# A change to a kernel

A Trainium2 kernel in raw Bass. Each change is traced through the code before it is run; then its result is given, and at the end why.

## The inputs

From the reference program:

~~~python
kernel_name = 'mk_decoder_preln_d1_seqx_r4_866df9'
~~~

The reference program's inputs, by name, type and shape:

~~~text
x: float32 [16, 256, 256]
ctx_1024: float32 [16, 256, 256]
L0_attn_ln1_w: float32 [256]
L0_attn_Wq: float32 [256, 256]
L0_attn_Wk: float32 [256, 256]
L0_attn_Wv: float32 [256, 256]
L0_attn_rel_bias: float32 [32, 16]
L0_attn_scale: float32 [16]
L0_attn_Wo: float32 [256, 256]
L0_attn_ln2_w: float32 [256]
L0_attn_W1: float32 [256, 1024]
L0_attn_W2: float32 [1024, 256]
L0_xattn_Wq: float32 [256, 256]
L0_xattn_Wk: float32 [256, 256]
L0_xattn_Wv: float32 [256, 256]
L0_xattn_Wo: float32 [256, 256]
L0_xattn_lambda_param: float32 []
L0_xattn_ln1_g: float32 [256]
L0_xattn_ln1_b: float32 [256]
L0_xattn_ln2_g: float32 [256]
L0_xattn_ln2_b: float32 [256]
L0_xattn_ffn_w1: float32 [256, 1024]
L0_xattn_ffn_b1: float32 [1024]
L0_xattn_ffn_w2: float32 [1024, 256]
L0_xattn_ffn_b2: float32 [256]
L0_ffn_scale: float32 [256]
L0_ffn_centroids: float32 [8, 256]
L0_ffn_up_w: float32 [8, 256, 1024]
L0_ffn_down_w: float32 [8, 512, 256]
~~~

## The kernel

This version passes the check below. Parts that the changes do not touch are left out, as marked.

~~~python
from contextlib import ExitStack
import numpy as np
import concourse.bass as bass
import concourse.mybir as mybir
F32 = mybir.dt.float32
F32R = mybir.dt.float32r
F16 = mybir.dt.float16
BF16 = mybir.dt.bfloat16
I32 = mybir.dt.int32
U32 = mybir.dt.uint32
ALU = mybir.AluOpType
ACT = mybir.ActivationFunctionType
AX_X = mybir.AxisListType.X
P = 128
B, S, D = 16, 256, 256
T = S // P
C = D // P
H0, D0 = 16, 16
H1, D1 = 8, 32
HID = 1024
J = HID // P
E = 8
EH = 512
EJ = EH // P
BUCKETS = 32
NT = B * T
TILES_MAX = NT + E - 1
SHARED = 23040
QUARTERS = 4
ROUTE_IN_TILE = 25
ROUTE_EXPERTS = ROUTE_IN_TILE + QUARTERS + 3
ROUTE_ALL = ROUTE_EXPERTS + 6
RN_STEPS = 15
SCOLS = S + P + 1
GROUP = 4
TOP_BANKS = (3, 7)
COPIES = P // H0
NPA, NPB = 8, 6
def a_s(*heads):
    return ("score", "A", heads)
def b_s(*heads):
    return ("score", "B", heads)
PLAN = [a_s(0, 1), a_s(2, 3), ("lengths", "C", 0), ("out", "D", 0), ("out", "D", 1), ("rows", "C", 0)]
# ... lines 44 to 47 left out
def _banks():
    out = []
    def add(banks, jobs):
        out.extend((job, banks[n % len(banks)]) for n, job in enumerate(jobs))
    out += [("A.xn", 0), ("B.ctx", 1), ("D.q", 2), ("A.qk0", 4), ("A.qk1", 5), ("B.k", 2), ("B.x", 1), ("A.v", 6)]
    out += [("B.q_", 3), ("D.h0", 7), ("B.m0", 1), ("B.m1", 2), ("B.m2", 3), ("B.m3", 0), ("B.v", 7), ("B.m4", 1)]
    out += [("B.m5", 2), ("D.h1", 4), ("B.m6", 0), ("B.m7", 1), ("D.h2", 5), ("A.q0", 3), ("A.k0", 0), ("A.q1", 1)]
    out += [("A.k1", 2), ("D.h3", 4), ("B.max", 6)]
    of = {("A", 0): 4, ("A", 2): 7, ("B", 0): 6, ("B", 1): 4}
    scores = 0
    for what, st, n in PLAN:
        if what == "score":
            for head in n:
                out.append((f"{st}.s{head}", (1, 2, 3, 0)[scores % 4]))
                scores += 1
        if what == "weigh" and (st, n) in of:
            out.append((f"{st}.o{n // 2 if st == 'A' else n}", of[st, n]))
        if what == "distances":
            out.append(("C.dist", 7))
        if what == "rows":
            out.append(("C.xn", 7))
        if (what, n) == ("out", 0):
            out.append(("D.out", 5))
    add((7, 6), ["A.wo", "B.wo"])
    add((0,), ["A.z"])
    add((1, 2, 3, 0), [f"A.h{n}" for n in range(4)])
    add((4,), ["A.out"])
    return out
UNSIGNALLED = ("A.o0", "A.o1", "B.o0", "B.o1")
BANKS, BANK_OF = {}, {}
for _job, _bank in _banks():
    BANK_OF[_job] = _bank
    BANKS.setdefault(_bank, []).append(_job)
SPLIT = ("w01", "w02",)
SPLIT_FROM = 3
PHASES = [(0, 1, "P"), (1, 1, "PA"), (2, 1, "PAB"), (3, 1, "PABD"), (4, B - 4, "PABDC"), (B, 1, "ABDC"),
          (B + 1, 1, "BDC"), (B + 2, 1, "DC"), (B + 3, 1, "C")]
class Turn:
    def __init__(self, phase, k):
        self.first, self.count, self.stages = PHASES[phase]
        self.phase, self.k = phase, k
    def batch(self, stage):
        return self.k + (self.first - "PABDC".index(stage))
    def _before(self, job, counted):
        bank = [j for j in BANKS[BANK_OF[job]] if counted(j)]
        before = sum(n * sum(j[0] in st for j in bank) for _, n, st in PHASES[:self.phase])
        mine = [j for j in bank if j[0] in self.stages]
        return self.k * len(mine) + (before + mine.index(job))
    def used(self, job):
        return self._before(job, lambda j: True)
    def signalled(self, job):
        return self._before(job, lambda j: j not in UNSIGNALLED)
def build(nc, d):
    ctx = ExitStack()
    with ctx:
        _build(nc, d, ctx)
def _build(nc, d, ctx):
    def sem(name):
        return ctx.enter_context(nc.semaphore(name))
    def sbuf(stack, name, shape, dt=F32):
        return stack.enter_context(nc.sbuf_tensor(name, shape, dt))
    LONE = (mybir.EngineType.Pool, mybir.EngineType.SP)
    s_passed = {e: sem(f"waits_passed_{n}") for n, e in enumerate(LONE + (mybir.EngineType.DVE,))}
    def wait(eng, s, value, lone=False):
        if isinstance(value, int):
            if value > 0:
                eng.wait_ge(s, value)
            return
        eng.wait_ge(s, value)
        if lone or eng.engine in LONE:
            eng.sem_inc(s_passed[eng.engine], 1)
    toep = nc.dram_tensor("toep", (H0, P, 3 * P), F32, kind="Internal")
    rows_x = nc.dram_tensor("rows_x", (B * S, D), F32, kind="Internal")
    rows_skip = nc.dram_tensor("rows_skip", (B * S, D), F32, kind="Internal")
    hi_of = {name: nc.dram_tensor(f"rounded_{name}", (P, C * HID), F32, kind="Internal") for name in SPLIT}
    low_of = {name: nc.dram_tensor(f"low_{name}", (P, C * HID), F32, kind="Internal") for name in SPLIT}
    bank = [ctx.enter_context(nc.psum_tensor(f"bank{n}", [P, 512], F32)) for n in range(8)]
    bank_full = [sem(f"bank_full{n}") for n in range(8)]
    bank_free = [sem(f"bank_free{n}") for n in range(8)]
    def claim(pe, turn, job):
        wait(pe, bank_free[BANK_OF[job]], turn.used(job))
        return bank[BANK_OF[job]]
    def full(eng, turn, job):
        wait(eng, bank_full[BANK_OF[job]], turn.signalled(job) + 1)
        return bank[BANK_OF[job]]
    def taken(eng, turn, job, lone=False):
        wait(eng, bank_free[BANK_OF[job]], turn.used(job) + 1, lone)
    def f_sem(job):
        return bank_full[BANK_OF[job]]
    def e_sem(job):
        return bank_free[BANK_OF[job]]
# ... lines 139 to 165 left out
        def carve(name, shape, dt=F32):
            n = int(np.prod(shape[1:]))
            place[name] = at[0]
            words = n if dt not in (F16, BF16) else n // 2
            start = at[0]
            at[0] += -(-words // 8) * 8
            assert at[0] <= SHARED, f"{name} finds no room"
            view = shared[0:shape[0], start:start + words]
            if dt != F32:
                view = view.bitcast(dt)
            dims = "abcd"[:len(shape) - 1]
            return view.rearrange(f"p ({' '.join(dims)}) -> p {' '.join(dims)}", **dict(zip(dims, shape[1:])))
# ... lines 178 to 183 left out
    w11 = p1("w11", [P, C, HID])
# ... lines 185 to 203 left out
    b_zT = p1("b_zT", [P, C, S])
# ... lines 205 to 231 left out
    def doubles(stack, sizes, wanted):
        made, at = {}, 0
        for name, words in sizes:
            if name not in wanted:
                sbuf(stack, f"under_{name}", [P, words])
                continue
            alias, shape = wanted[name]
            made[alias] = sbuf(stack, alias, shape, F32R)
            if words > C * HID and name != "made0":
                sbuf(stack, f"above_{name}", [P, words - int(np.prod(shape[1:]))])
        return made
# ... lines 243 to 250 left out
    w11_hi, w11_low, d_qT_hi, d_qT_low, a_hT_low = (r1[n] for n in (
        "w11_hi", "w11_low", "d_qT_hi", "d_qT_low", "a_hT_low"))
# ... lines 253 to 255 left out
    def in_a(name, shape, dt=F32):
        words = int(np.prod(shape[1:])) // (2 if dt == F16 else 1)
        in_pa.append((name, words))
        return sbuf(pa, name, shape, dt)
# ... lines 260 to 262 left out
    w01 = in_a("w01", [P, C, HID])
    w02 = in_a("w02", [P, J, D])
# ... lines 265 to 289 left out
    flat_h = a_hT[:].rearrange("p j s -> p (j s)")
    def flat(ap):
        return ap.rearrange("p a b -> p (a b)")
    s_hi, s_low, s_round = (sem(n) for n in (
        "weights_rounded_aside", "weights_low_parts_made", "weights_rounded"))
    s_low_out, s_low_in = ({name: sem(f"low_part_of_{name}_{way}") for name in SPLIT} for way in ("out", "in"))
# ... lines 296 to 302 left out
    PER_BATCH = {
# ... lines 304 to 312 left out
    sig = {name: sem(name) for name in PER_BATCH}
    def after(eng, name, batch, n=None, lone=False):
        per = PER_BATCH[name]
        wait(eng, sig[name], batch * per + (per if n is None else n), lone)
    s_toep, s_tp, s_bd, s_bmax, s_eb, s_cent, s_lam, s_pe_setup, s_sc = map(sem, (
        "toeplitz_written", "toeplitz_read", "bias_by_distance", "bias_prefix_max", "eb_made",
        "centroid_norms", "lambda_chain", "pe_setup", "qscale_made"))
    def bc(ap, n):
        return ap.unsqueeze(len(ap.shape)).to_broadcast(list(ap.shape) + [n])
    def over_t(ap):
        return ap.unsqueeze(1).to_broadcast([P, T, D])
    def tok(t):
        return slice(t * P, (t + 1) * P)
    block = ctx.enter_context(nc.Block())
    ctx.enter_context(nc.allow_non_contiguous_dma(reason="a few vectors laid over partitions, once"))
    def w_view(ap):
        return ap.rearrange("(c p) n -> p c n", p=P)
    def on_all(ap):
        return ap.rearrange("(o n) -> o n", o=1).to_broadcast([P, ap.shape[0]])
    bias_loads = [(onehot, d["bucket_onehot"]), (relb[:], d["L0_attn_rel_bias"])]
# ... lines 333 to 356 left out
    BIAS_LOADED, ALL_LOADED, QK_LOADED, V_LOADED, A_LOADED, LATER_LOADED = (
        16 * len(loads) for loads in (bias_loads, setup_loads, qk_loads, v_loads, a_loads, later_loads))
    CONSTS = 9
# ... lines 360 to 362 left out
    def of_batch(tiles, b):
        one = tiles[b:b + 1] if isinstance(b, int) else tiles[bass.ds(b, 1)]
        return one.rearrange("o p t n -> (o p) t n")
    def each(eng, body, skip=0):
        for phase, (_, count, _) in list(enumerate(PHASES))[skip:]:
            if count == 1:
                body(Turn(phase, 0))
            else:
                with eng.Fori(0, count) as k:
                    body(Turn(phase, k))
# ... lines 373 to 382 left out
    weight_hi = {"w01": w01_hi, "w02": w02_hi, "w11": w11_hi}
# ... lines 384 to 424 left out
    BY_TILE = {"m_loaded": 16, "m_skip": 16, "m_row": 1, "m_x": 1, "m_xT": 1, "m_up": 1, "m_silu": 1,
               "m_h": 1, "m_ht": 1, "m_hT": 1, "m_down": 1, "m_out": 1, "m_stored": 16}
    mig = [{name: sem(f"{name}{u}") for name in BY_TILE} for u in range(2)]
    def after_tile(eng, name, k, u, n=1):
        wait(eng, mig[u][name], (k + n) * BY_TILE[name])
    def phase1_over(eng):
        after(eng, "c_expert", B - 1)
        after(eng, "c_rows", B - 1)
        after(eng, "c_stored", B - 1)
    PAIRS = (TILES_MAX - 1) // 2
    H_BANK, DOWN_BANK = (6, 2), (7, 4)
    def tile_steps(eng, body):
        body(0, 2, 2, 2)
        with eng.Fori(0, PAIRS - 3) as k:
            body(k + 1, 2, 2, 2)
        body(PAIRS - 2, 2, 2, TILES_MAX - 2 * PAIRS)
        body(PAIRS - 1, 2, TILES_MAX - 2 * PAIRS, 0)
        if TILES_MAX > 2 * PAIRS:
            body(PAIRS, 1, 0, 0)
    @block.sync
    def _(sp):
# ... lines 446 to 452 left out
        sp.wait_ge(s_bd, 2)
        by_row = toep.ap().rearrange("h (g i) m -> (h g) i m", g=COPIES)
        sp.dma_start(by_row, bd.unsqueeze(1).to_broadcast([P, P // COPIES, 3 * P])).then_inc(s_toep, 16)
        sp.wait_ge(s_toep, 16)
        for half, loaded in enumerate((s_tp, s_tp2)):
            for t in range(T):
                shifted = bass.AP(tensor=toep, offset=half * 8 * 3 * P * P + P + (T - 1 - t) * P,
                                  ap=[[3 * P - 1, P], [3 * P * P, 8], [1, P]])
                sp.dma_start(eb[:, 8 * half:8 * half + 8, tok(t)], shifted).then_inc(loaded, 16)
        for dst, src in a_loads:
            sp.dma_start(dst, src).then_inc(s_a_loaded, 16)
        for dst, src in later_loads:
            sp.dma_start(dst, src).then_inc(s_later, 16)
        def load_experts():
            after(sp, "b_xl", B - 1)
            for e in range(E):
                sp.dma_start(up[:, e], w_view(d["L0_ffn_up_w"][e])).then_inc(s_wmoe, 16)
                sp.dma_start(down[:, e], w_view(d["L0_ffn_down_w"][e])).then_inc(s_wmoe, 16)
        def turn(it):
            if it.first == B + 1:
                load_experts()
            if "P" in it.stages and it.first > 0:
                b = it.batch("P")
                after(sp, "a_xl", b - 1)
                after(sp, "a_kept", b - 1)
                sp.dma_start(x_in[:], of_batch(x_tiles, b)).then_inc(sig["a_loaded"], 16)
            if "A" in it.stages:
                if "B" in it.stages:
                    taken(sp, it, "B.ctx")
                sp.dma_start(c_in[:], of_batch(ctx_tiles, it.batch("A"))).then_inc(sig["b_loaded"], 16)
            if it.first == SPLIT_FROM - 1:
                for n, name in enumerate(SPLIT):
                    sp.wait_ge(s_hi, n + 1)
                    sp.dma_start(hi_of[name].ap(), made_low[n % 2].bitcast(F32)).then_inc(s_hi_out[name], 16)
                    sp.wait_ge(s_low, n + 1)
                    sp.dma_start(low_of[name].ap(), made_low[n % 2].bitcast(F32)).then_inc(s_low_out[name], 16)
                for name in SPLIT:
                    sp.wait_ge(s_low_out[name], 16)
            if it.first == SPLIT_FROM:
                full(sp, Turn(SPLIT_FROM - 1, 0), "A.out")
                for name in SPLIT:
                    sp.dma_start(flat(weight_hi[name][:]).bitcast(F32), hi_of[name].ap()).then_inc(s_round, 16)
            if "C" in it.stages:
                b = it.batch("C")
                after(sp, "c_rows", b)
                sp.dma_start(of_batch(x_rows, b), c_rows[:, :, 0:D]).then_inc(sig["c_stored"], 16)
                sp.dma_start(of_batch(skip_rows, b), c_rows[:, :, D:]).then_inc(sig["c_stored"], 16)
            if "A" in it.stages and it.first >= SPLIT_FROM:
                full(sp, it, f"A.s{H0 - 1}")
                sp.dma_start(flat(w01_low[:]).bitcast(F32), low_of["w01"].ap()).then_inc(s_low_in["w01"], 16)
                after(sp, "a_p_used", it.batch("A"))
                sp.dma_start(flat(w02_low[:]).bitcast(F32), low_of["w02"].ap()).then_inc(s_low_in["w02"], 16)
        each(sp, turn)
    @block.scalar
    def _(act):
        copy = nc.scalar.copy
        for dst, src in v_loads:
            nc.scalar.dma_start(dst, src).then_inc(s_v, 16)
        act.wait_ge(s_setup_dma, ALL_LOADED)
        nc.scalar.activation(lam[:, 1:2], lam[:, 0:1], ACT.Exp, scale=-1.0).then_inc(s_lam, 1)
        def copy_tops(rounds):
            for n in rounds:
                act.wait_ge(s_top_full, n + 1)
                pair = bias_max[n // 4][:, 2 * (n % 4):2 * (n % 4) + 2]
                copy(pair, bank[TOP_BANKS[n % 2]][:].rearrange("p (h s) -> p h s", s=S)).then_inc(s_top, 1)
        copy_tops(range(4))
        def bias_exp():
            for q in range(H0 // GROUP):
                act.wait_ge(s_eb, 2 * q + 2)
                part = eb[:, GROUP * q:GROUP * q + GROUP, 0:S + P]
                nc.scalar.activation(part, part, ACT.Exp).then_inc(s_exp, 1)
        def round_aside(which):
            for n in which:
                if n == 0:
                    act.wait_ge(s_w, 4 * C + 3)
                if n == 2:
                    act.wait_ge(s_low_out[SPLIT[0]], 16)
                copy(made_low[n % 2], flat(weight[SPLIT[n]][:])).then_inc(s_hi, 1)
        def evacuate(it, job, dst, view=None):
            src = full(act, it, job)[:]
            copy(dst, src if view is None else view(src)).then_inc(e_sem(job), 1)
        def turn(it):
            A, Bb, Dd, Cc = (st in it.stages for st in "ABDC")
            a, b, dd, c = (it.batch(st) for st in "ABDC")
            def scaled_rows():
                after(act, "c_norms", c)
                for t in range(T):
                    after(act, "c_xs", c, t + 1)
                    nc.scalar.activation(c_rows[:, t, 0:D], c_rows[:, t, 0:D], ACT.Copy, scale=c_sc[:, 6, t:t + 1]
                                         ).then_inc(sig["c_rows"], 1)
            if it.first == SPLIT_FROM:
                for name in SPLIT:
                    act.wait_ge(s_low_out[name], 16)
            if A:
                evacuate(it, "A.xn", a_xnT[:].rearrange("p c s -> p (c s)"))
            if Bb:
                evacuate(it, "B.ctx", b_ctxT[:].rearrange("p c s -> p (c s)"))
            if Dd:
                evacuate(it, "D.q", b_zT[:].rearrange("p c s -> p (c s)"))
            if A:
                for t in range(T):
                    ps = full(act, it, f"A.qk{t}")
                    nc.scalar.activation(a_sq[:, t], ps[:], ACT.Square).then_inc(sig["a_squares"], 1)
            if A:
                if it.first == 1:
                    copy_tops(range(4, 8))
            def high(job, dst):
                ps = full(act, it, job)
                copy(dst[:].rearrange("p c s -> p (c s)"), ps[:]).then_inc(sig["b_hi"], 1)
            if Bb:
                high("B.k", b_kh)
                evacuate(it, "B.x", b_xT[:].rearrange("p c s -> p (c s)"))
            if Bb:
                high("B.q_", b_qh)
            def hidden(n):
                ps = full(act, it, f"D.h{n}")
                nc.scalar.activation(b_hT[:, 2 * n], ps[:, 0:S], ACT.Relu, bias=b11[:, 2 * n:2 * n + 1])
                nc.scalar.activation(b_hT[:, 2 * n + 1], ps[:, S:], ACT.Relu,
                                     bias=b11[:, 2 * n + 1:2 * n + 2]).then_inc(e_sem(f"D.h{n}"), 1)
            if Dd:
                hidden(0)
            if it.first == SPLIT_FROM - 1:
                round_aside((0,))
            if A:
                for t in range(T):
# ... lines 578 to 590 left out
            if A:
                if not isinstance(a, int) or a > 0:
                    after(act, "b_mv", a - 1)
                copy(x_keep[:], x_in[:]).then_inc(sig["a_kept"], 1)
                if it.first == 1:
                    bias_exp()
# ... lines 597 to 616 left out
            if Bb:
                if Dd:
                    after(act, "x1_kept2", dd)
                copy(x1_keep[:], x1[:]).then_inc(sig["x1_kept"], 1)
            for what, st, n in PLAN:
                if st not in it.stages:
# ... lines 623 to 630 left out
                for head in n if what == "score" else ():
                    ps = full(act, it, f"{st}.s{head}")
                    if st == "A":
                        after(act, "a_p_used", a, head // GROUP + 1 - NPA // GROUP)
                        nc.scalar.activation(a_p[:, head % NPA], ps[:, 0:SCOLS],
                                             ACT.Exp).then_inc(e_sem(f"A.s{head}"), 1)
                    else:
                        before = b * (H1 // GROUP) + ((head - NPB) // GROUP + 1 if head >= NPB else 0)
                        wait(act, sig["b_p_used"], before)
                        nc.scalar.activation(b_p[:, head % NPB].rearrange("p t s -> p (t s)"), ps[:],
                                             ACT.Exp).then_inc(e_sem(f"B.s{head}"), 1)
            if A and it.first >= SPLIT_FROM:
                copy(flat(a_zT_hi[:]), full(act, it, "A.z")[:]).then_inc(sig["a_zhi"], 1)
            elif A:
                evacuate(it, "A.z", a_xnT[:].rearrange("p c s -> p (c s)"))
            if A:
                taken(act, it, "A.wo")
                for t in range(T):
                    nc.scalar.activation(a_sq[:, t, 0:D], a_xl[:, t], ACT.Square,
                                         accum_out=a_ms[:, t:t + 1]).then_inc(sig["a_ms"], 1)
                for n in range(4):
                    ps = full(act, it, f"A.h{n}")
                    dst = flat(a_hT[:, 2 * n:2 * n + 2])
                    if it.first >= SPLIT_FROM:
                        nc.scalar.activation(flat(a_hT_hi[:, 2 * n:2 * n + 2]), ps[:], ACT.Relu).then_inc(sig["a_hhi"], 1)
                    else:
                        nc.scalar.activation(dst, ps[:], ACT.Relu).then_inc(e_sem(f"A.h{n}"), 1)
            if "P" in it.stages:
                p = it.batch("P")
                after(act, "a_norms", p)
                if A:
                    taken(act, it, "A.z")
                    after(act, "a_xy", a)
                for t in range(T):
                    nc.scalar.activation(a_xl[:, t], x_in[:, t], ACT.Identity, scale=a_sc[:, 1, t:t + 1],
                                         bias=a_sc[:, 7, t:t + 1]).then_inc(sig["a_xl"], 1)
        each(act, turn)
        act.wait_ge(s_iota, 8)
        act.wait_ge(s_route, ROUTE_IN_TILE)
        nc.scalar.activation(number[:, :, 1], in_tile[:], ACT.Copy, scale=io_p[:, 0:1]).then_inc(s_numbered, 1)
        def transposed(k, u):
            after_tile(act, "m_x", k, u)
            copy(m_xT[:, u].rearrange("p c s -> p (c s)"), bank[u][:, 0:C * P]).then_inc(mig[u]["m_xT"], 1)
        def step(k, n, nxt, nxt2):
            for u in range(n):
                after_tile(act, "m_up", k, u)
                nc.scalar.activation(m_sg[:, u], bank[3 + 2 * u][:], ACT.Silu).then_inc(mig[u]["m_silu"], 1)
                after_tile(act, "m_ht", k, u)
                copy(m_hT[:, u].rearrange("p j s -> p (j s)"), bank[H_BANK[u]][:]).then_inc(mig[u]["m_hT"], 1)
            for u in range(nxt):
                transposed(k + 1, u)
# ... lines 682 to 687 left out
        def const(ins):
            ins.then_inc(s_const, 1)
            done[0] += 1
# ... lines 691 to 715 left out
        def power(out, in_, name):
            pool.tensor_tensor(out, in_, mhalf[:, 0:out.shape[-1]], ALU.pow).then_inc(sig[name], 1)
# ... lines 718 to 742 left out
        def layer(mv, rs, name, batch, eps):
            pool.tensor_scalar(rs[:, 0], mv[:, :, 1], eps, None, ALU.add).then_inc(sig[name], 1)
            after(pool, name, batch, 1)
            power(rs[:, 1], rs[:, 0], name)
        def turn(it):
            A, Bb, Dd, Cc = (st in it.stages for st in "ABDC")
            a, b, dd, c = (it.batch(st) for st in "ABDC")
            if A:
                for t in range(T):
                    after(pool, "a_hi", a, 2 * t + 2)
                    hat = a_hat[:, t].rearrange("p (h d) -> p h d", d=D0)
                    for slot in (2, 3):
                        ins = pool.tensor_tensor(a_split[:, t, H0:, slot, :], hat[:, H0:], a_split[:, t, H0:, 0, :],
                                                 ALU.subtract)
                    ins.then_inc(sig["a_lo_k"], 1)
                if Dd:
                    after(pool, "a_lo_q", a)
            if Dd:
                if Cc:
                    after(pool, "c_stats", c)
                after(pool, "b_q", dd)
                pool.tensor_tensor(d_q[:], b_q[:], over_t(vecs[:, G1]), ALU.mult).then_inc(sig["b_qb2"], 1)
                after(pool, "b_qb2", dd, 1)
                pool.tensor_tensor(d_q[:], d_q[:], over_t(vecs[:, B1]), ALU.add).then_inc(sig["b_qb2"], 1)
                if Cc:
                    after(pool, "c_x2", c)
                after(pool, "x1_kept", dd)
                pool.tensor_tensor(x1_keep2[:], x1_keep[:], over_t(vecs[:, B2]), ALU.add).then_inc(sig["x1_kept2"], 1)
            if it.first == 1:
                mask_bias()
            if A:
                after(pool, "a_ms", a)
                pool.tensor_scalar(a_rz[:, 0], a_ms[:], 1.0 / D, 1e-6, ALU.mult, ALU.add).then_inc(sig["a_rz"], 1)
                after(pool, "a_rz", a, 1)
                power(a_rz[:, 1], a_rz[:, 0], "a_rz")
                after(pool, "a_kept", a)
                pool.tensor_tensor(x_keep[:], x_keep[:], a_xl[:], ALU.add).then_inc(sig["a_xy"], 1)
            if Bb:
                after(pool, "b_mv2", b)
                layer(b_mv2, b_rs2, "b_norm2", b, 1e-5)
            if "P" in it.stages:
                p = it.batch("P")
                after(pool, "a_mv", p)
                layer_then_rms(a_mv, a_sc, "a_norms", p, 1e-5)
            if Dd:
                after(pool, "c_mv", dd)
                layer(c_mv, c_rs, "c_norm", dd, 1e-5)
            if A:
                after(pool, "b_mv", a)
                layer(b_mv, b_rs, "b_norm", a, 1e-5)
            if Dd:
                after(pool, "c_mv2", dd)
                layer_then_rms(c_mv2, c_sc, "c_norms", dd, 1e-5)
# ... lines 796 to 809 left out
        def gather(dst, src, rows, name, u):
            pool.indirect_dma_start(out=dst[:, u], out_offset=None, in_=src.ap(),
                                    in_offset=bass.IndirectOffsetOnAxis(ap=rows, axis=0)
                                    ).then_inc(mig[u][name], 16)
# ... lines 814 to 838 left out
    def _(dve):
        tt, ts = dve.tensor_tensor, dve.tensor_scalar
        def scale_rows(w, n, loaded, value):
            dve.wait_ge(loaded, value)
            for c in range(C):
                ts(w[:, c], w[:, c], ln0[:, n, c:c + 1], None, ALU.mult).then_inc(s_w, 1)
        def scale_b_weights():
            dve.wait_ge(s_later, LATER_LOADED)
            ts(w1q[:], w1q[:], float(D1) ** -0.5, None, ALU.mult).then_inc(s_w, 1)
            dve.wait_ge(s_lam, 4)
            ts(w1o[:], w1o[:], lam[:, 0:1], None, ALU.mult).then_inc(s_w, 1)
        def fold_gain():
            dve.wait_ge(s_fold, 1)
            tt(b11[:], bank[0][:, 0:J], b11[:], ALU.add).then_inc(s_w, 1)
            for c in range(C):
                ts(w11[:, c], w11[:, c], gain1[:, 0, c:c + 1], None, ALU.mult).then_inc(s_w, 1)
        def subtract_maxima():
            for q in range(H0 // GROUP):
                if q % 2 == 0:
                    dve.wait_ge((s_tp, s_tp2)[q // 2], 16 * T)
                dve.wait_ge(s_top, 2 * q + 2)
                heads = slice(GROUP * q, GROUP * q + GROUP)
                top = bias_max[q // 2][:, GROUP * (q % 2):GROUP * (q % 2) + GROUP]
                tt(eb[:, heads, S:S + P], eb[:, heads, P:S], top[:, :, 0:P], ALU.subtract).then_inc(s_eb, 1)
                dve.wait_ge(s_eb, 2 * q + 1)
                tt(eb[:, heads, 0:S], eb[:, heads, 0:S], top, ALU.subtract).then_inc(s_eb, 1)
        def low_parts(which):
            for n in which:
                dve.wait_ge(s_hi, n + 1)
                dve.wait_ge(s_hi_out[SPLIT[n]], 16)
                tt(made_low[n % 2], flat(weight[SPLIT[n]][:]), made_low[n % 2].bitcast(F32), ALU.subtract).then_inc(s_low, 1)
        def rest(it, job, dst, hi, name, n=None):
            ps = full(dve, it, job)
            first = SPLIT_FROM - 1 if name[0] == "a" else 0
            wait(dve, sig[name], (it.batch("D" if name == "d_qhi" else "A") - first) * PER_BATCH[name] + (n or 1))
            if n:
                ins = dve.scalar_tensor_tensor(flat(dst), ps[:], 0.0, flat(hi).bitcast(F32), ALU.max, ALU.subtract)
            else:
                ins = tt(flat(dst), ps[:], flat(hi).bitcast(F32), ALU.subtract)
            ins.then_inc(e_sem(job), 1)
        def rest_of_hidden(it, which):
            for n in which:
                part = slice(2 * n, 2 * n + 2)
                rest(it, f"A.h{n}", a_hT_low[:, part], a_hT_hi[:, part], "a_hhi", n + 1)
        def stats(x, st, mv, s_stats, s_mv, batch):
            for t in range(T):
                dve.bn_stats(st[:, t], x[:, t]).then_inc(sig[s_stats], 1)
            for t in range(T):
                after(dve, s_stats, batch, t + 1, lone=True)
                dve.bn_aggr(mv[:, t], st[:, t]).then_inc(sig[s_mv], 1)
        def shifted(out, x, mv, scale, name):
            for t in range(T):
                ts(out[:, t], x[:, t], mv[:, t, 0:1], scale[:, t:t + 1], ALU.subtract,
                   ALU.mult).then_inc(sig[name], 1)
# ... lines 893 to 918 left out
        def turn(it):
# ... lines 920 to 938 left out
            def low(job, n, lo, hi):
                after(dve, "b_hi", b, n)
                tt(lo[:].rearrange("p c s -> p (c s)"), bank[BANK_OF[job]][:],
                   hi[:].bitcast(F32).rearrange("p c s -> p (c s)"), ALU.subtract).then_inc(e_sem(job), 1)
# ... lines 943 to 945 left out
                def link(ins, ready=True):
                    ins.then_inc(sig["a_rn"], 1)
                    step[0] += 1
                    if ready:
                        after(dve, "a_rn", a, step[0])
# ... lines 951 to 954 left out
                         t == T - 1)
                link(ts(xh, x, -0.5, None, ALU.mult), False)
                link(ts(u.bitcast(I32), x.bitcast(I32), 1, None, ALU.logical_shift_right))
                link(ts(y.bitcast(I32), u.bitcast(I32), -1.0, float(0x5f3759df), ALU.mult, ALU.add))
                for n in range(3):
                    if n == 1:
                        between()
                    link(tt(u, xh, y, ALU.mult))
                    link(tt(w, u, y, ALU.mult))
                    link(dve.scalar_tensor_tensor(y, w, 1.5, y, ALU.add, ALU.mult))
                link(tt(a_rn[:].rearrange("p t h -> p (t h)"), y, qscale[:].rearrange("p t h -> p (t h)"),
                        ALU.mult), False)
            if A:
                for t in range(T):
                    after(dve, "a_squares", a, t + 1)
                    dve.tensor_reduce(a_ss[:, t], a_sq[:, t].rearrange("p (h d) -> p h d", d=D0), AX_X,
                                      ALU.add).then_inc(sig["a_sumsq"], 1)
            if Bb:
                low("B.k", 1, b_kl, b_kh)
            def low_q():
                if Cc:
                    after(dve, "c_norms", c)
                    for t in range(T):
                        dve.scalar_tensor_tensor(c_rows[:, t, 0:D], c_x2[:, t], c_mv2[:, t, 0:1], vecs[:, FSC],
                                                 ALU.subtract, ALU.mult).then_inc(sig["c_xs"], 1)
                if Bb:
                    low("B.q_", 2, b_ql, b_qh)
# ... lines 982 to 991 left out
            def maxima(jobs):
                for n in jobs if Bb else ():
                    ps = full(dve, it, f"B.m{n}")
                    dve.tensor_reduce(b_nm[:, n // 4, :, n % 4, 0:1], ps[:].rearrange("p (m s) -> p m s", s=S), AX_X,
                                      ALU.max, negate=True).then_inc(e_sem(f"B.m{n}"), 1)
# ... lines 997 to 1062 left out
            if Dd:
                after(dve, "c_norm", dd)
                for t in range(T):
                    dve.scalar_tensor_tensor(b_f[:, t], b_f[:, t], c_mv[:, t, 0:1], vecs[:, G2], ALU.subtract,
                                             ALU.mult).then_inc(sig["c_gain"], 1)
                after(dve, "c_stored", dd - 1)
                after(dve, "x1_kept2", dd)
                for t in range(T):
                    after(dve, "c_gain", dd, t + 1)
                    dve.scalar_tensor_tensor(c_x2[:, t], b_f[:, t], c_rs[:, 1, t:t + 1], x1_keep2[:, t], ALU.mult,
                                             ALU.add).then_inc(sig["c_x2"], 1)
            if it.first == SPLIT_FROM - 1:
                low_parts((1,))
            if A:
                ps = full(dve, it, "A.out")
                after(dve, "a_xy", a)
                after(dve, "a_rz", a)
                if Bb:
                    after(dve, "x1_kept", b)
                for t in range(T):
                    ins = dve.scalar_tensor_tensor(x1[:, t], ps[:, t * D:(t + 1) * D], a_rz[:, 1, t:t + 1],
                                                   x_keep[:, t], ALU.mult, ALU.add)
                ins.then_inc(e_sem("A.out"), 1)
                taken(dve, it, "A.out")
                stats(x1, b_st, b_mv, "b_stats", "b_mv", a)
            if Dd:
                after(dve, "c_x2", dd)
                stats(c_x2, c_st, c_mv2, "c_stats2", "c_mv2", dd)
            if A:
                after(dve, "b_norm", a)
                shifted(b_xl, x1, b_mv, b_rs[:, 1], "b_xl")
            if it.first == 1:
                fold_gain()
        dve.memset(bd, 0.0).then_inc(s_bd, 1)
        dve.memset(qscale[:, :, H0:], 1.0).then_inc(s_sc, 1)
        dve.wait_ge(s_bias, BIAS_LOADED)
        tt(relb_rows, bc(relb[:], COPIES), bc(qscale[0:BUCKETS, 0, 0:H0], COPIES), ALU.mult).then_inc(s_relb, 1)
        dve.wait_ge(s_bd, 1)
        dve.wait_ge(s_pe_setup, 1)
        dve.tensor_copy(bd[:, P:P + S], bank[0][:, 0:S]).then_inc(s_bd, 1)
        dve.wait_ge(s_bd, 2)
        dve.tensor_tensor_scan(bmax[:, 1:S], bd[:, P + 1:P + S], bd[:, P + 1:P + S], -3.0e38, ALU.max,
                               ALU.max).then_inc(s_bmax, 1)
        dve.tensor_copy(bmax[:, 0:1], bd[:, P + 1:P + 2]).then_inc(s_bmax, 1)
# ... lines 1107 to 1134 left out
        def chain(ins):
            ins.then_inc(s_route, 1)
            link[0] += 1
            dve.wait_ge(s_route, link[0])
        def over(ap, n, m):
            return ap.unsqueeze(1).to_broadcast([P, n, m])
        chain(tt(oh[:], bc(expert_of[:], E), over(io_e[:], NT, E), ALU.is_equal))
# ... lines 1142 to 1181 left out
        def of_tile(which, i):
            return r_id[:, which, i:i + 1] if isinstance(i, int) else r_id[:, which, bass.ds(i, 1)]
# ... lines 1184 to 1200 left out
    def _(pe):
        mm = nc.tensor.matmul
        def product(out, lhsT, rhs, first=True, last=True, **kw):
            return mm(out, lhsT=lhsT, rhs=rhs, start=first, stop=last, **kw)
# ... lines 1205 to 1215 left out
        def spread_tops(rounds):
            for n in rounds:
                if n >= 2:
                    pe.wait_ge(s_top, n - 1)
                for h in (2 * n, 2 * n + 1):
                    row = ident[:, COPIES * h:COPIES * h + 1].to_broadcast([P, P])
                    ins = product(bank[TOP_BANKS[n % 2]][:, h % 2 * S:h % 2 * S + S], row, top_rows)
                ins.then_inc(s_top_full, 1)
# ... lines 1224 to 1227 left out
        def transposes(it, job, x):
            ps = claim(pe, it, job)
            for c in range(C):
                for t in range(T):
                    ins = nc.tensor.transpose(ps[:, c * S + t * P:c * S + (t + 1) * P], x[:, t, c * P:(c + 1) * P],
                                              ident[:])
            ins.then_inc(f_sem(job), 1)
        def rows_out(it, job, xT, w, of_tile=tok):
            ps = claim(pe, it, job)
            for t in range(T):
                for c in range(C):
                    ins = product(ps[:, t * D:(t + 1) * D], xT[:, c, of_tile(t)], w[:, c, :], c == 0, c == C - 1)
            ins.then_inc(f_sem(job), 1)
        def cols_out(it, job, xT, w, first_chunk):
            ps = claim(pe, it, job)
            for m in range(2):
                for c in range(C):
                    at = (first_chunk + m) * P
                    ins = product(ps[:, m * S:(m + 1) * S], w[:, c, at:at + P], xT[:, c, :], c == 0, c == C - 1)
            ins.then_inc(f_sem(job), 1)
        def split_cols_out(it, job, xT, xT_low, w, w_low, first_chunk, hi_ready=None):
            ps = claim(pe, it, job)
            for m in range(2):
                at = slice((first_chunk + m) * P, (first_chunk + m + 1) * P)
                for c in range(C):
                    product(ps[:, m * S:(m + 1) * S], w[:, c, at], xT[:, c, :], c == 0, False)
                for c in range(C):
                    product(ps[:, m * S:(m + 1) * S], w_low[:, c, at], xT[:, c, :], False, False)
                if m == 0 and hi_ready:
                    taken(pe, it, hi_ready)
                for c in range(C):
                    ins = product(ps[:, m * S:(m + 1) * S], w[:, c, at], xT_low[:, c, :], False,
                                  c == C - 1)
            ins.then_inc(f_sem(job), 1)
        def scores_a(it, heads):
            rows = {n: slice(64 * (n % 2), 64 * (n % 2) + 64) for n in heads}
            ps = {n: claim(pe, it, f"A.s{n}") for n in heads}
            for n in heads:
                product(ps[n][:, 0:S], a_kT[rows[n], n // 2, 0:P], a_qT[rows[n], n // 2, :])
            for n in heads:
                product(ps[n][:, S:SCOLS], a_kT[rows[n], n // 2, P:], a_qT[rows[n], n // 2, 0:SCOLS - S]
                        ).then_inc(f_sem(f"A.s{n}"), 1)
# ... lines 1270 to 1282 left out
        def weigh(it, st, n):
# ... lines 1284 to 1295 left out
            else:
# ... lines 1297 to 1299 left out
                for kt in range(T):
                    for half in range(2):
                        for j in range(GROUP):
                            h = GROUP * n + j
                            lhs = ones[:, 0:D1] if half else b_v[:, kt, h * D1:(h + 1) * D1]
                            ins = product(ps[32 * j:32 * j + 32, half * S:(half + 1) * S], lhs, b_p[:, h % NPB, kt],
                                          kt == 0 and half == 0, False, skip_group_check=True,
                                          tile_position=(0, 32 * j))
                ins.then_inc(sig["b_p_used"], 1)
        def turn(it):
            A, Bb, Dd, Cc = (st in it.stages for st in "ABDC")
# ... lines 1311 to 1317 left out
            if Bb:
                after(pe, "b_loaded", b)
                transposes(it, "B.ctx", c_in)
            if Dd:
                after(pe, "b_q", dd)
                transposes(it, "D.q", b_q)
            if A:
# ... lines 1325 to 1330 left out
            if Bb:
                taken(pe, it, "B.ctx")
                cols_out(it, "B.k", b_ctxT, w1k, 0)
                after(pe, "b_xl", b)
                transposes(it, "B.x", b_xl)
            if A:
                if it.first == 1:
                    pe.wait_ge(s_v, V_LOADED)
                    pe.wait_ge(s_w, 2 * C)
                rows_out(it, "A.v", a_xnT, w0v)
                if it.first == 1:
                    spread_tops(range(4, 8))
                    pe.wait_ge(s_top, 8)
            if Bb:
                taken(pe, it, "B.x")
                cols_out(it, "B.q_", b_xT, w1q, 0)
            if Dd:
                taken(pe, it, "D.q")
                cols_out(it, "D.h0", b_zT, w11, 0)
            def rough(jobs):
                ps = {n: claim(pe, it, f"B.m{n}") for n in jobs}
                for m in range(C):
                    for n in jobs:
                        r = 32 * (n % 4)
                        ins = product(ps[n][:, m * S:(m + 1) * S], b_qh[r:r + 32, m, tok(n // 4)],
                                      b_kh[r:r + 32, m, :])
                        if m == C - 1:
                            ins.then_inc(f_sem(f"B.m{n}"), 1)
            if Bb:
                after(pe, "b_hi", b)
                rough(range(4))
            if Bb:
                rows_out(it, "B.v", b_ctxT, w1v)
                rough((4, 5))
            if Dd:
                cols_out(it, "D.h1", b_zT, w11, 2)
            if Bb:
                rough((6, 7))
            if Dd:
                cols_out(it, "D.h2", b_zT, w11, 4)
            for t in range(T):
                if A:
                    for n, name in enumerate(("q", "k")):
                        after(pe, f"a_lo_{name}", a, t + 1)
                        ps = claim(pe, it, f"A.{name}{t}")[:].bitcast(F16)
                        for g in range(H0 // 2):
                            h = n * H0 + 2 * g
                            ins = nc.tensor.transpose(
                                ps[:, g * P:(g + 1) * P],
                                a_split[:, t, h:h + 2].rearrange("p h s d -> p (h s d)"), ident16[:])
                        ins.then_inc(f_sem(f"A.{name}{t}"), 1)
            if Dd:
                cols_out(it, "D.h3", b_zT, w11, 6)
            if Bb:
                for n in (4, 5, 6, 7):
                    taken(pe, it, f"B.m{n}")
                ps = claim(pe, it, "B.max")
                for m in range(C):
                    for t in range(T):
                        ins = nc.tensor.transpose(ps[:, m * S + t * P:m * S + (t + 1) * P],
                                                  b_nm[:, t, m].rearrange("p j w -> p (j w)"), ident[:])
                ins.then_inc(f_sem("B.max"), 1)
            if A:
                taken(pe, it, f"A.q{T - 1}")
                taken(pe, it, f"A.k{T - 1}")
                taken(pe, it, "A.v")
            def out_eighth(n):
                if n == 0:
                    claim(pe, it, "D.out")
                t, ps = n // 4, bank[BANK_OF["D.out"]]
                for j in range(2 * (n % 4), 2 * (n % 4) + 2):
                    if t == 0 and j % 2 == 0:
                        taken(pe, it, f"D.h{j // 2}")
                    ins = product(ps[:, t * D:(t + 1) * D], b_hT[:, j, tok(t)], w12[:, j, :], j == 0, j == J - 1)
                if n == 7:
                    ins.then_inc(f_sem("D.out"), 1)
            for what, st, n in PLAN:
                if st not in it.stages:
                    continue
                if what == "score":
# ... lines 1411 to 1448 left out
            if A:
                if it.first == SPLIT_FROM:
                    pe.wait_ge(s_round, 16 * len(SPLIT))
                if it.first >= SPLIT_FROM:
                    wait(pe, sig["a_zhi"], a - (SPLIT_FROM - 1) + 1)
                    wait(pe, s_low_in["w01"], (a - (SPLIT_FROM - 1)) * 16 + 16)
                else:
                    taken(pe, it, "A.z")
# ... lines 1457 to 1465 left out
                if it.first >= SPLIT_FROM:
                    wait(pe, s_low_in["w02"], (a - (SPLIT_FROM - 1)) * 16 + 16)
                for t in range(T):
                    for j in range(J):
# ... lines 1470 to 1489 left out
        flat = oh[:].rearrange("p n e -> p (n e)")
        product(bank[0][:, 0:NT * E], tri[:], flat)
        product(bank[1][:, 0:NT * E], ones[:], flat).then_inc(s_pp, 1)
        pe.wait_ge(s_numbered, 2)
        for n in range(NT):
# ... lines 1495 to 1501 left out
        def transpose_in(k, u):
            after_tile(pe, "m_loaded", k, u)
            after_tile(pe, "m_xT", k, u, 0)
            for c in range(C):
                ins = nc.tensor.transpose(bank[u][:, c * P:(c + 1) * P], m_in[:, u, c * P:(c + 1) * P], ident[:])
            ins.then_inc(mig[u]["m_x"], 1)
# ... lines 1508 to 1515 left out
            def up_half(u, half):
                for c in range(C):
                    w = up[:, bass.ds(expert[u], 1), c, half * EH:(half + 1) * EH]
                    ins = product(bank[2 + 2 * u + half][:], m_xT[:, u, c], w.rearrange("p o n -> p (o n)"),
                                  c == 0, c == C - 1)
                return ins
            def turn_hidden(u):
                after_tile(pe, "m_h", k, u)
                if u == 0:
                    after_tile(pe, "m_hT", k, 0, 0)
                for j in range(EJ):
                    ins = nc.tensor.transpose(bank[H_BANK[u]][:, j * P:(j + 1) * P], m_h[:, u, j * P:(j + 1) * P],
                                              ident[:])
                ins.then_inc(mig[u]["m_ht"], 1)
            def down_tile(u):
                after_tile(pe, "m_hT", k, u)
                if u == 0:
                    after_tile(pe, "m_out", k, 0, 0)
                for j in range(EJ):
                    w = down[:, bass.ds(expert[u], 1), j, :]
                    ins = product(bank[DOWN_BANK[u]][:, 0:D], m_hT[:, u, j], w.rearrange("p o n -> p (o n)"), j == 0,
                                  j == EJ - 1)
                ins.then_inc(mig[u]["m_down"], 1)
# ... lines 1539 to 1559 left out
_INS = ["x", "ctx_1024", "L0_attn_ln1_w", "L0_attn_Wq", "L0_attn_Wk", "L0_attn_Wv", "L0_attn_rel_bias",
# ... lines 1561 to 1564 left out
def bucket_onehot():
    dist = np.arange(S)
    exact = BUCKETS // 2
    safe = np.maximum(dist, 1).astype(np.float32)
    ratio = np.log(safe / np.float32(exact)) / np.float32(np.log(128 / exact)) * np.float32(BUCKETS - exact)
    bucket = np.where(dist < exact, dist, np.minimum(exact + ratio.astype(np.int32), BUCKETS - 1))
    return (np.arange(BUCKETS)[:, None] == bucket[None, :]).astype(np.float32)
def kernel(**inputs):
# ... lines 1573 to 1576 left out
    for name in _INS:
# ... lines 1578 to 1581 left out
        d[name] = nc.dram_tensor(f"in_{name}", a.shape, mybir.dt.from_np(a.dtype), kind="ExternalInput").ap()
    a = bucket_onehot()
    arrays["in_bucket_onehot"] = a
    d["bucket_onehot"] = nc.dram_tensor("in_bucket_onehot", a.shape, F32, kind="ExternalInput").ap()
    d["out"] = nc.dram_tensor("out_rows", (B * S, D), F32, kind="ExternalOutput").ap()
# ... lines 1587 to 1590 left out
~~~

## The check

Each version is built for the chip and then run in the instruction-level simulator with its race detector on. The run must end, and the outputs must be finite and agree with the reference within bounds. A version can fail by a data race, a semaphore race, a deadlock, NaN or inf, wrong values, a read of memory that it has not written, or a refusal by the build. The simulator fills memory that was never written with NaN and refuses most reads of bytes that still belong to an earlier tile.

## Change 1, to the kernel above

~~~diff
--- before.py
+++ after.py
@@ -78,7 +78,7 @@
 for _job, _bank in _banks():
     BANK_OF[_job] = _bank
     BANKS.setdefault(_bank, []).append(_job)
-SPLIT = ("w01", "w02",)
+SPLIT = ("w11", "w01", "w02",)
 SPLIT_FROM = 3
 PHASES = [(0, 1, "P"), (1, 1, "PA"), (2, 1, "PAB"), (3, 1, "PABD"), (4, B - 4, "PABDC"), (B, 1, "ABDC"),
           (B + 1, 1, "BDC"), (B + 2, 1, "DC"), (B + 3, 1, "C")]
@@ -471,6 +471,10 @@
         def turn(it):
             if it.first == B + 1:
                 load_experts()
+            if it.first == SPLIT_FROM:
+                full(sp, Turn(SPLIT_FROM - 1, 0), "A.out")
+                for name in SPLIT:
+                    sp.dma_start(flat(weight_hi[name][:]).bitcast(F32), hi_of[name].ap()).then_inc(s_round, 16)
             if "P" in it.stages and it.first > 0:
                 b = it.batch("P")
                 after(sp, "a_xl", b - 1)
@@ -488,10 +492,6 @@
                     sp.dma_start(low_of[name].ap(), made_low[n % 2].bitcast(F32)).then_inc(s_low_out[name], 16)
                 for name in SPLIT:
                     sp.wait_ge(s_low_out[name], 16)
-            if it.first == SPLIT_FROM:
-                full(sp, Turn(SPLIT_FROM - 1, 0), "A.out")
-                for name in SPLIT:
-                    sp.dma_start(flat(weight_hi[name][:]).bitcast(F32), hi_of[name].ap()).then_inc(s_round, 16)
             if "C" in it.stages:
                 b = it.batch("C")
                 after(sp, "c_rows", b)
@@ -502,6 +502,9 @@
                 sp.dma_start(flat(w01_low[:]).bitcast(F32), low_of["w01"].ap()).then_inc(s_low_in["w01"], 16)
                 after(sp, "a_p_used", it.batch("A"))
                 sp.dma_start(flat(w02_low[:]).bitcast(F32), low_of["w02"].ap()).then_inc(s_low_in["w02"], 16)
+            if "B" in it.stages:
+                after(sp, "b_p_used", it.batch("B"))
+                sp.dma_start(flat(w11_low[:]).bitcast(F32), low_of["w11"].ap()).then_inc(s_low_in["w11"], 16)
         each(sp, turn)
     @block.scalar
     def _(act):
@@ -548,7 +551,7 @@
             if Bb:
                 evacuate(it, "B.ctx", b_ctxT[:].rearrange("p c s -> p (c s)"))
             if Dd:
-                evacuate(it, "D.q", b_zT[:].rearrange("p c s -> p (c s)"))
+                copy(flat(d_qT_hi[:]), full(act, it, "D.q")[:]).then_inc(sig["d_qhi"], 1)
             if A:
                 for t in range(T):
                     ps = full(act, it, f"A.qk{t}")
@@ -655,6 +658,8 @@
                         nc.scalar.activation(flat(a_hT_hi[:, 2 * n:2 * n + 2]), ps[:], ACT.Relu).then_inc(sig["a_hhi"], 1)
                     else:
                         nc.scalar.activation(dst, ps[:], ACT.Relu).then_inc(e_sem(f"A.h{n}"), 1)
+            if it.first == SPLIT_FROM - 1:
+                round_aside((2,))
             if "P" in it.stages:
                 p = it.batch("P")
                 after(act, "a_norms", p)
@@ -964,6 +969,8 @@
                     link(dve.scalar_tensor_tensor(y, w, 1.5, y, ALU.add, ALU.mult))
                 link(tt(a_rn[:].rearrange("p t h -> p (t h)"), y, qscale[:].rearrange("p t h -> p (t h)"),
                         ALU.mult), False)
+            if Dd:
+                rest(it, "D.q", d_qT_low[:], d_qT_hi[:], "d_qhi")
             if A:
                 for t in range(T):
                     after(dve, "a_squares", a, t + 1)
@@ -1091,6 +1098,8 @@
             if A:
                 after(dve, "b_norm", a)
                 shifted(b_xl, x1, b_mv, b_rs[:, 1], "b_xl")
+            if it.first == SPLIT_FROM - 1:
+                low_parts((2,))
             if it.first == 1:
                 fold_gain()
         dve.memset(bd, 0.0).then_inc(s_bd, 1)
@@ -1345,8 +1354,11 @@
                 taken(pe, it, "B.x")
                 cols_out(it, "B.q_", b_xT, w1q, 0)
             if Dd:
+                if it.first == SPLIT_FROM:
+                    pe.wait_ge(s_round, 16 * len(SPLIT))
                 taken(pe, it, "D.q")
-                cols_out(it, "D.h0", b_zT, w11, 0)
+                wait(pe, s_low_in["w11"], dd * 16 + 16)
+                split_cols_out(it, "D.h0", d_qT_hi, d_qT_low, w11_hi, w11_low, 0)
             def rough(jobs):
                 ps = {n: claim(pe, it, f"B.m{n}") for n in jobs}
                 for m in range(C):
@@ -1363,11 +1375,11 @@
                 rows_out(it, "B.v", b_ctxT, w1v)
                 rough((4, 5))
             if Dd:
-                cols_out(it, "D.h1", b_zT, w11, 2)
+                split_cols_out(it, "D.h1", d_qT_hi, d_qT_low, w11_hi, w11_low, 2)
             if Bb:
                 rough((6, 7))
             if Dd:
-                cols_out(it, "D.h2", b_zT, w11, 4)
+                split_cols_out(it, "D.h2", d_qT_hi, d_qT_low, w11_hi, w11_low, 4)
             for t in range(T):
                 if A:
                     for n, name in enumerate(("q", "k")):
@@ -1380,7 +1392,7 @@
                                 a_split[:, t, h:h + 2].rearrange("p h s d -> p (h s d)"), ident16[:])
                         ins.then_inc(f_sem(f"A.{name}{t}"), 1)
             if Dd:
-                cols_out(it, "D.h3", b_zT, w11, 6)
+                split_cols_out(it, "D.h3", d_qT_hi, d_qT_low, w11_hi, w11_low, 6)
             if Bb:
                 for n in (4, 5, 6, 7):
                     taken(pe, it, f"B.m{n}")
~~~

### Trace

1. Inventory, in diff order.
   - `SPLIT` grows to ("w11", "w01", "w02"), so `hi_of`, `low_of`, `s_hi_out`, `s_low_out` and `s_low_in` gain w11, and n runs 0..2 over `made_low[n % 2]`.
   - SP: the reload into `weight_hi` moves to the head of turn 3 and carries three DMAs. A second SP block loads `w11_low` after `b_p_used` in every B turn.
   - ACT: D.q (bank 2) goes to `d_qT_hi` with `d_qhi`, no longer to `b_zT` with `bank_free2`. `round_aside((2,))` joins turn 2.
   - DVE: `rest(it, "D.q", ...)` early in D turns; `low_parts((2,))` late in turn 2.
   - PE: D.h0..h3 (banks 7, 4, 5, 4) use `split_cols_out`; waits on `s_round` and `s_low_in["w11"]` are added.

2. New names. `w11_hi`, `w11_low`, `d_qT_hi` and `d_qT_low` come from the unchanged `r1` unpacking. `weight_hi` has a w11 key, and `rest` already names "d_qhi". The `PER_BATCH` entries, the `weight` map and the exact overlay map are left out. No new allocation is printed in SBUF; the two new DRAM tensors are P × 2048 fp32, 1 MiB each.

3. Is w11 final when rounded? For n=0, ACT waits `s_w >= 4 * C + 3` = 11. `fold_gain` adds 1+C = 3, `scale_b_weights` 2, and the remaining 6 fit three scalings of C=2. Reaching 11 therefore includes the gain scaling of w11 in turn 1. That is the right value for w11 as well as for w01.

4. Reuse of `made_low[0]` by n=2. Could ACT overwrite it while a DMA still reads? For n=0: `s_hi` 1, SP sends hi; DVE waits `s_hi_out["w11"] >= 16`, writes low, `s_low` 1; SP sends low. ACT at n=2 waits `s_low_out[SPLIT[0]] >= 16`, which now means w11, the previous user of that slot. DVE at n=2 waits `s_hi >= 3` and `s_hi_out["w02"] >= 16` before writing. Each full 16 marks one DMA complete, since every such semaphore serves one transfer.

5. Can turn 2 lock? SP needs `s_hi` 1, `s_low` 1, `s_hi` 2, `s_low` 2, `s_hi` 3, `s_low` 3. The calls for ACT n=1 and DVE n=0 sit in omitted lines; both existed for the two-name split. DVE `low_parts((1,))` stands before its A.out work and needs only ACT n=1 and SP. ACT n=2 needs the w11 low store, which SP issues before it waits for `s_hi` 2. DVE n=2 follows `b_xl` and needs ACT n=2 plus the w02 hi store. SP issued the loads of x and context for turn 2 before the block. No printed wait points back.

6. Does n=2 keep the scratch occupied too late? Apart from ACT's wait at n=2 and SP's waits at the end of its block, turn-2 work after n=0 has no printed wait on the low stores before reusing memory; for turn 3 the protection is ACT's loop `act.wait_ge(s_low_out[name], 16)`, now over all three names. ACT's first turn-3 copies follow it, and `rest` follows ACT's `d_qhi`. Pool's `d_q` write follows `a_lo_q`, downstream of turn-3 A work. The DVE lines 920-938 are hidden, so their writes cannot be compared with the overlay.

7. Reload of the rounded weights. SP has finished `s_low_out` 16 for three names at the end of turn 2; each implies that ACT and DVE finished reading that source and that the hi store landed (DVE waited for it). `full(sp, Turn(SPLIT_FROM - 1, 0), "A.out")` adds that PE is through turn 2's A products, and matmuls complete in program order. Moving the block ahead of the x and context loads drops no wait that the reload's data need. PE in turn 3 waits `16 * len(SPLIT)` = 48 before D.h0, exactly three whole DMAs. SP does not need D.h0 to reach them. Had the block stayed after `taken(sp, it, "B.ctx")`, it would be no different for correctness.

8. `w11_low` traffic. Loads run in B turns: turn 2 (b=0) through B+1 (b=15), 16 loads. D runs turns 3 through 18 (dd=0..15). PE waits `dd * 16 + 16`: 16 at turn 3, 128 for dd=7, 256 for dd=15. The load for b waits for both `b_p_used` increments of b, and PE reaches those only after that turn's D.h3 read the previous contents; so nothing is overwritten under a matmul. Is it clobbered before the next D? If it overlays `b_p`, the next exponentials wait for B scores that PE issues after D.h3. Two loads are never in flight: PE waits for load b-1 before producing `b_p_used` for b. `low_of["w11"]` has landed before the first load. The turn-B+1 load follows `load_experts`, which waits for `b_xl` only; the destination overlap of the experts is hidden, but B itself still works in its buffers in that turn.

9. The D.q handover. Old ACT increment of `bank_free2` is gone, and `rest` supplies exactly one: `ins.then_inc(e_sem(job), 1)`. For dd=0 DVE waits `d_qhi >= 1`, for dd=7, 8. ACT's read of bank 2 is complete before DVE reads it, so the two readers do not collide. B.k, the next user of bank 2, waits on that increment through `claim`. PE's `taken(pe, it, "D.q")` therefore covers both halves, hi through DVE's wait. The next turn's D.q transposes come after D.h3 on PE, so rewriting `d_qT_hi` or `d_qT_low` follows the last read.

10. A cycle through DVE? PE stalls at B.k until DVE runs `rest`; DVE needs D.q full and ACT's copy, and both precede B.k. ACT's order D.q, squares, B.k agrees, and `rest` sits before `low("B.k", ...)`. Work ahead of it on DVE is partly hidden.

11. Operands. `d_qT_hi` and `d_qT_low` are F32R tiles like `a_zT_hi` and the A lows. DVE's subtraction reads one PSUM and one SBUF input, which satisfies the rule in the Trainium skill's PSUM page that a VectorE instruction takes at most one PSUM tensor. ACT reads PSUM and writes SBUF.

12. Product arithmetic. Per m: hi·hi with `c == 0` as start, low·hi, hi·low with stop on the last c. The m=1 start clears bits over the bank, but m=0 is already complete, so its data stay. The sum omits only low·low. `hi_ready` is None, closed by the earlier `taken`. ACT `hidden` still frees each D.h bank.

13. Weighing. No printed line yields a fault. The riskiest new access is the late reuse of `made_low[0]` for w02, closed by `act.wait_ge(s_low_out[SPLIT[0]], 16)` and the turn-3 ACT wait; next is `w11_low`, closed by `after(sp, "b_p_used", ...)`. The residual doubt is the unseen overlay of `d_qT_low` and the scratch. The forecast is a pass.

Verdict before the run: it passes the check (chance of passing: 84 in 100).

### Result

The version passed the check. It also gave the right result on a Trainium2 chip.

## Why change 1 passed

A near version deadlocked:

~~~text
DeadlockException: Deadlock detected!
simulate(): machine quiescent with 27 timeline(s) still parked — deadlock:
  core 0 I-115: parked on SemWait { wait: SyncWait { sync_type: semaphore, id: 151, ant_name: Some("a_kept"), wait_mode: sem_ge_imm, wait_value: Some(3), wait_reg: None }, receive_overhead_ns: 0 }
  core 0 I-1361: parked on SemWait { wait: SyncWait { sync_type: semaphore, id: 155, ant_name: Some("a_hi"), wait_mode: sem_ge_imm, wait_value: Some(10), wait_reg: None }, receive_overhead_ns: 35 }
[cut]
~~~

From that version to this one:

~~~diff
--- before.py
+++ after.py
@@ -472,4 +472,8 @@
             if it.first == B + 1:
                 load_experts()
+            if it.first == SPLIT_FROM:
+                full(sp, Turn(SPLIT_FROM - 1, 0), "A.out")
+                for name in SPLIT:
+                    sp.dma_start(flat(weight_hi[name][:]).bitcast(F32), hi_of[name].ap()).then_inc(s_round, 16)
             if "P" in it.stages and it.first > 0:
                 b = it.batch("P")
@@ -489,8 +493,4 @@
                 for name in SPLIT:
                     sp.wait_ge(s_low_out[name], 16)
-            if it.first == SPLIT_FROM:
-                full(sp, Turn(SPLIT_FROM - 1, 0), "A.out")
-                for name in SPLIT:
-                    sp.dma_start(flat(weight_hi[name][:]).bitcast(F32), hi_of[name].ap()).then_inc(s_round, 16)
             if "C" in it.stages:
                 b = it.batch("C")
~~~

The riskiest place is SP's order in turn 3. D.h0 is now the first product to need the rounded weights: PE runs `pe.wait_ge(s_round, 16 * len(SPLIT))`, 48, before `split_cols_out(it, "D.h0", ...)`. ACT waits for D.h0 in `hidden(0)`, and only later on that queue runs `copy(x_keep[:], x_in[:]).then_inc(sig["a_kept"], 1)`.

In the near version the reload stood behind `after(sp, "a_kept", b - 1)`. In turn 3, P is batch 3 and A is batch 2, so SP wants 3, and turn 3's own copy supplies the third increment. The cycle is SP on `a_kept`, ACT on D.h0, PE on `s_round`, SP. The message shows `a_kept` at 3 for I-115, likely SP's wait. I-1361 wants `a_hi` 10, likely Pool's first turn-3 wait, held behind the same stall; its producer is left out.

Here the reload stands ahead of that wait. Its own wait, `full(sp, Turn(SPLIT_FROM - 1, 0), "A.out")`, needs only turn 2. In the kernel before the change, D.h0 used plain `w11`, and `s_round` was first waited for before A's feed-forward products, after D.h0 had freed ACT. The code and message give the rule: a load must not queue behind a wait that its consumer can help to meet only after that same load has landed.

The trace in hindsight. The forecast was right. Step 7 nearly decided it: the moved reload needs only turn 2, and "SP does not need D.h0 to reach them" is true. Its last claim is false: "Had the block stayed after `taken(sp, it, "B.ctx")`, it would be no different for correctness". SP would first need `a_kept` 3, which ACT gives only after D.h0, so it deadlocks. Step 13 therefore names `made_low[0]` as the riskiest access and misses the line order that matters. The result settles, for the simulated run and one chip run, the doubts left open over the unseen overlay in steps 6, 8 and 13; those steps rested on left-out lines.

To carry over. When a new, earlier consumer waits for a load, list every wait ahead of that load on its issuing queue and check that none needs an increment that comes after the consumer in the same turn; a hunk that only moves the load may be what prevents the cycle.
